# A change to a kernel

A Trainium2 kernel in Tile for eight cores. Each change is traced through the code before it is run; then its result is given, and at the end why.

## The inputs

From the reference program:

~~~python
kernel_name = 'mk_xattn_ffn_d1_seqx_r4_8b2873'
~~~

The reference program's inputs, by name, type and shape, before any split over the cores:

~~~text
x: bfloat16 [32, 128, 256]
ctx_768: bfloat16 [32, 128, 192]
L0_xattn_Wq: bfloat16 [256, 256]
L0_xattn_bq: bfloat16 [256]
L0_xattn_Wk: bfloat16 [192, 256]
L0_xattn_bk: bfloat16 [256]
L0_xattn_Wv: bfloat16 [192, 256]
L0_xattn_bv: bfloat16 [256]
L0_xattn_Wo: bfloat16 [256, 256]
L0_xattn_bo: bfloat16 [256]
L0_ffn_clip_x: bfloat16 [1]
L0_ffn_clip_down: bfloat16 [1]
L0_ffn_w_gate: bfloat16 [704, 256]
L0_ffn_w_up: bfloat16 [704, 256]
L0_ffn_w_down: bfloat16 [256, 704]
~~~

## The kernel

This version passes the check below.

~~~python
import numpy as np
from concourse.libnrt import get_dma_mask_from_physical, logical_to_physical_core_id
import concourse.tile as tile
from concourse import bass, mybir
F32 = mybir.dt.float32
BF16 = mybir.dt.bfloat16
I8 = mybir.dt.int8
AF = mybir.ActivationFunctionType
OP = mybir.AluOpType
AX = mybir.AxisListType
ET = mybir.EngineType
GROUPS = [list(range(8))]
B, T, C, CK, H, D, I = 4, 128, 256, 192, 16, 16, 704
NT = B * T
IR = I // 8
HR = C // 8
MAGIC = 12582912.0
EPS = 1e-5
CLAMP = 10000.0
def input_shard_spec():
    ax = ("core_a", "core_b", "hbm")
    return {
        "x": (ax, None, None),
        "ctx_768": (ax, None, None),
        "L0_ffn_w_gate": (ax, None),
        "L0_ffn_w_up": (ax, None),
        "L0_ffn_w_down": (ax, None),
    }
def kernel(tc, ins, outs):
    nc = tc.nc
    out = outs[0]
    from contextlib import ExitStack
    V, A, P, PE = nc.vector, nc.scalar, nc.gpsimd, nc.tensor
    with ExitStack() as es:
        cst = es.enter_context(tc.sbuf_pool(name="cst", bufs=1))
        sb = es.enter_context(tc.sbuf_pool(name="sb", bufs=1))
        wk = es.enter_context(tc.sbuf_pool(name="wk", bufs=3))
        es.enter_context(tc.manual_schedule(engines={ET.PE, ET.Activation, ET.DVE, ET.Pool, ET.SP}))
        xta = cst.tile([128, B, C], BF16, name="xta")
        xt = [xta[:, 2 * h : 2 * h + 2, :] for h in range(2)]
        ct = [cst.tile([128, 2, CK], BF16, name=f"ct{h}") for h in range(2)]
        wq = cst.tile([128, 2, C], BF16, name="wq")
        bq = cst.tile([1, C], BF16, name="bq")
        wk_ = cst.tile([97, 2, C], BF16, name="wk_")
        wv_ = cst.tile([97, 2, C], BF16, name="wv_")
        wo = cst.tile([128, 2, C], BF16, name="wo")
        bo = cst.tile([128, C], BF16, name="bo")
        clips = cst.tile([1, 2], BF16, name="clips")
        wgu = cst.tile([IR, 2, C], BF16, name="wgu")
        wd = cst.tile([HR, I], BF16, name="wd")
        V.memset(bo[:], 0.0)
        A.dma_start(out=ct[0][:], in_=ins["ctx_768"][0:2].rearrange("b q c -> q b c"))
        nc.sync.dma_start(out=xt[0], in_=ins["x"][0:2].rearrange("b q c -> q b c"))
        nc.sync.dma_start(out=xt[1], in_=ins["x"][2:4].rearrange("b q c -> q b c"))
        A.dma_start(out=wk_[0:96, :, :], in_=ins["L0_xattn_Wk"].rearrange("(t p) n -> p t n", p=96))
        nc.sync.dma_start(out=wk_[96:97, 1, :], in_=ins["L0_xattn_bk"][None, :])
        nc.sync.dma_start(out=wq[:], in_=ins["L0_xattn_Wq"].rearrange("(t p) n -> p t n", p=128))
        nc.sync.dma_start(out=bq[:], in_=ins["L0_xattn_bq"][None, :])
        nc.sync.dma_start(out=wv_[0:96, :, :], in_=ins["L0_xattn_Wv"].rearrange("(t p) n -> p t n", p=96))
        nc.sync.dma_start(out=wv_[96:97, 1, :], in_=ins["L0_xattn_bv"][None, :])
        nc.sync.dma_start(out=ct[1][:], in_=ins["ctx_768"][2:4].rearrange("b q c -> q b c"))
        nc.sync.dma_start(out=wo[:], in_=ins["L0_xattn_Wo"].rearrange("(t p) n -> p t n", p=128))
        nc.sync.dma_start(out=bo[0:1, :], in_=ins["L0_xattn_bo"][None, :])
        A.preload_act_table_set("natural_log_exp_and_others")
        ident = cst.tile([128, 128], BF16, name="ident")
        identf = cst.tile([128, 128], F32, name="identf")
        mask = cst.tile([128, 2], F32, name="mask")
        warm = cst.tile([128, 512], BF16, name="warm")
        eps_t = cst.tile([128, 1], F32, name="eps_t")
        ones_b = cst.tile([1, 256], BF16, name="ones_b")
        ones_k = cst.tile([128, 128], BF16, name="ones_k")
        cT = sb.tile([97, 2, NT], BF16, name="cT")
        Va = sb.tile([128, B, H, D + 1], BF16, name="Va")
        P.memset(ident[:], 0.0)
        P.affine_select(ident[:], ident[:], [[-1, 128]], OP.not_equal, 1.0, 0, 1)
        V.memset(warm[:], 0.0)
        V.memset(cT[96:97, :, :], 1.0)
        V.memset(eps_t[:], EPS)
        mhalf = cst.tile([128, 1], F32, name="mhalf")
        V.memset(mhalf[:], -0.5)
        V.memset(ones_b[:], 1.0)
        P.memset(ones_k[:], 1.0)
        V.tensor_reduce(
            mask[:], ident[:].rearrange("p (g a e) -> p a g e", g=4, a=2), AX.XY, OP.add
        )
        P.memset(Va[:, :, :, D : D + 1], 1.0)
        P.dma_start(out=wgu[:, 0, :], in_=ins["L0_ffn_w_gate"][:, :])
        P.dma_start(out=wgu[:, 1, :], in_=ins["L0_ffn_w_up"][:, :])
        P.dma_start(out=wd[:], in_=ins["L0_ffn_w_down"][:, :])
        P.dma_start(out=clips[:, 0:1], in_=ins["L0_ffn_clip_x"][None, :])
        P.dma_start(out=clips[:, 1:2], in_=ins["L0_ffn_clip_down"][None, :])
        P.tensor_copy(identf[:], ident[:])
        xn = sb.tile([128, B, C], BF16, name="xn")
        xnT = sb.tile([128, 2, NT], BF16, name="xnT")
        QT = sb.tile([128, 2, NT], BF16, name="QT")
        Km = sb.tile([128, 2, 2, NT], BF16, name="Km")
        st1 = sb.tile([128, B, 6], F32, name="st1")
        mv1 = sb.tile([128, B, 2], F32, name="mv1")
        rs1 = sb.tile([128, B], F32, name="rs1")
        qb = sb.tile([128, 2], F32, name="qb")
        kraw = sb.tile([128, 2, 2 * T], BF16, name="kraw")
        def rstd_of(rs, mv):
            A.activation(rs, mv, AF.Ln, bias=eps_t[:])
            A.activation(rs, rs, AF.Exp, scale=-0.5)
        x1 = sb.tile([128, B, C], F32, name="x1")
        xn2 = sb.tile([128, B, C], F32, name="xn2")
        amx = sb.tile([128, B + 1], F32, name="amx")
        wdq = sb.tile([HR, I], BF16, name="wdq")
        msg = sb.tile([128, 4, IR], BF16, name="msg")
        msgd = sb.tile([128, 7, HR], BF16, name="msgd")
        ev = sb.tile([128, 4, 8, IR], BF16, name="ev")
        evd = sb.tile([128, 8, 7, HR], BF16, name="evd")
        P.memset(msgd[:], 0.0)
        krow = cst.tile([1, 2, 128], F32, name="krow")
        xq = sb.tile([128, 2, NT], BF16, name="xq")
        xq8 = sb.tile([128, 2, NT], I8, name="xq8")
        xTs = sb.tile([128, 2, 2 * T], F32, name="xTs")
        hT = sb.tile([128, 6, NT], BF16, name="hT")
        amh = sb.tile([128, 2, 6], F32, name="amh")
        V.memset(amh[:], 0.0)
        psA = es.enter_context(tc.psum_pool(name="psA", bufs=1))
        if True:
            inner = ExitStack()
            pools = {"ST": inner.enter_context(tc.psum_pool(name="psS", bufs=1))}
            def ps(shape, dt, name, tag, bufs):
                return pools.get(tag, psA).tile(shape, dt, name=name, tag=tag, bufs=bufs)
            misc = lambda shape, dt, name: ps(shape, dt, name, "misc", 2)
            def warm_up(n, w, cols=512):
                for _ in range(n):
                    PE.matmul(w[:, 0:cols], lhsT=warm[:, 0:128], rhs=warm[:, 0:cols], start=True, stop=True)
            def ctx_T(h):
                p = misc([96, 2, 2 * T], BF16, "cps")
                for bb in range(2):
                    for kt in range(2):
                        PE.transpose(p[:, kt, bb * T : (bb + 1) * T], ct[h][:, bb, kt * 96 : (kt + 1) * 96], ident[:])
                A.copy(cT[0:96, :, h * 256 : (h + 1) * 256], p[:])
            def k_mm(h, p, t):
                hs = slice(h * 256, (h + 1) * 256)
                cs = slice(t * 128, (t + 1) * 128)
                PE.matmul(p, lhsT=wk_[0:96, 0, cs], rhs=cT[0:96, 0, hs], start=True, stop=False)
                PE.matmul(p, lhsT=wk_[:, 1, cs], rhs=cT[:, 1, hs], start=False, stop=True)
            def k_evac(h, p, t, par, act):
                o = Km[:, t, par, h * 256 : (h + 1) * 256]
                if act:
                    A.activation(o, p, AF.Copy, scale=mask[:, par : par + 1])
                else:
                    V.tensor_scalar(o, p, mask[:, par : par + 1], None, OP.mult)
            def v_mm(h, *tag):
                p = ps([128, 2, C], F32, "vps", *(tag or ("misc", 2)))
                for bb in range(2):
                    ts = slice((2 * h + bb) * T, (2 * h + bb + 1) * T)
                    PE.matmul(p[:, bb, :], lhsT=cT[0:96, 0, ts], rhs=wv_[0:96, 0, :], start=True, stop=False)
                    PE.matmul(p[:, bb, :], lhsT=cT[:, 1, ts], rhs=wv_[:, 1, :], start=False, stop=True)
                return lambda: V.tensor_copy(Va[:, 2 * h : 2 * h + 2, :, 0:D], p[:].rearrange("p b (h d) -> p b h d", d=D))
            def ln1_stats(h, bb):
                V.bn_stats(st1[:, 2 * h + bb, :], xt[h][:, bb, :])
                V.bn_aggr(mv1[:, 2 * h + bb, :], st1[:, 2 * h + bb, :])
            def ln1_rstd(h):
                rstd_of(rs1[:, 2 * h : 2 * h + 2], mv1[:, 2 * h : 2 * h + 2, 1])
            def x_T(h, p, kt):
                for bb in range(2):
                    PE.transpose(p[:, bb * T : (bb + 1) * T], xn[:, 2 * h + bb, kt * 128 : (kt + 1) * 128], ident[:])
            def q_bias():
                p = ps([128, 2], F32, "qbp", "ST", 2)
                for t in range(2):
                    PE.matmul(p[:, t : t + 1], lhsT=bq[:, t * 128 : (t + 1) * 128], rhs=ones_b[:, 0:1], start=True, stop=True)
                V.tensor_scalar(qb[:], p[:], 0.25, None, OP.mult)
            def q_mm(h, p, t):
                hs = slice(h * 256, (h + 1) * 256)
                cs = slice(t * 128, (t + 1) * 128)
                for kt in range(2):
                    PE.matmul(p, lhsT=wq[:, kt, cs], rhs=xnT[:, kt, hs], start=kt == 0, stop=kt == 1)
            U = {}
            def rows(u):
                b, r = divmod(u, 4)
                return slice(b * T, (b + 1) * T), slice(32 * r, 32 * r + 32)
            def scores(p):
                ST = ps([128, 2, 4, T], F32, "ST", "ST", 2)
                for j in range(4):
                    for i in range(2):
                        ts, rs_ = rows(2 * p + i)
                        PE.matmul(
                            ST[:, i, j, :], lhsT=Km[rs_, j // 2, j % 2, ts], rhs=QT[rs_, j // 2, ts], start=True, stop=True
                        )
                U[p] = ST
            def exp(p):
                PT = wk.tile([128, 2, 4, T], BF16, name="PT", bufs=3)
                A.activation(PT[:], U[p][:], AF.Exp)
                U[2 * p, "PT"], U[2 * p + 1, "PT"] = PT[:, 0], PT[:, 1]
            O, X = {}, {}
            recs = sb.tile([128, B, H, 1], F32, name="recs")
            def PV(u):
                b, r = divmod(u, 4)
                if r == 0:
                    bank = ps([128, 512], F32, "O", "O", 2)
                    O[b] = bank[:, 0 : H * (D + 1)].rearrange("p (h d) -> p h d", d=D + 1)
                    U["rest"] = bank[:, 272:512]
                for j in range(4):
                    h = 8 * (j // 2) + 2 * r + (j % 2)
                    PE.matmul(O[b][:, h, :], lhsT=U[u, "PT"][:, j, :], rhs=Va[:, b, h, :], start=True, stop=True)
            def fill(n):
                for _ in range(n):
                    PE.matmul(U["rest"], lhsT=warm[:, 0:128], rhs=warm[:, 0:240], start=True, stop=True)
            def c1_rec(b):
                V.reciprocal(recs[:, b], O[b][:, :, D : D + 1])
            def c1_mul(b):
                On = wk.tile([128, H, D], BF16, name="On")
                V.tensor_tensor(On[:], O[b][:, :, 0:D], recs[:, b].to_broadcast([128, H, D]), OP.mult)
                X.setdefault(b, {})["On"] = On
            def c2(b):
                p = misc([128, 2, T], BF16, "oT_ps")
                On = X[b]["On"][:].rearrange("p h d -> p (h d)")
                for t in range(2):
                    PE.transpose(p[:, t, :], On[:, t * 128 : (t + 1) * 128], ident[:])
                X[b]["oT_ps"] = p
            def c2_copy(b, copy=V.tensor_copy):
                oT = wk.tile([128, 2, T], BF16, name="oT")
                copy(oT[:], X[b]["oT_ps"][:])
                X[b]["oT"] = oT
            def c3a(b):
                xp = ps([128, C], F32, "xp", *(("misc", 2) if b < 3 else ("O", 2)))
                PE.matmul(xp[:], lhsT=ident[:], rhs=xt[b // 2][:, b % 2, :], start=True, stop=False)
                PE.matmul(xp[:], lhsT=ones_k[:], rhs=bo[:], start=False, stop=False)
                X.setdefault(b, {})["xp"] = xp
            def c3b(b):
                for t in range(2):
                    PE.matmul(X[b]["xp"][:], lhsT=X[b]["oT"][:, t, :], rhs=wo[:, t, :], start=False, stop=t == 1)
            def c4_stats(b):
                X[b]["st"] = wk.tile([128, 6], F32, name="st2")
                V.bn_stats(X[b]["st"][:], X[b]["xp"][:])
            def c4_aggr(b):
                X[b]["mv"] = wk.tile([128, 2], F32, name="mv2")
                V.bn_aggr(X[b]["mv"][:], X[b]["st"][:])
            def c4_copy(b, copy=V.tensor_copy):
                copy(x1[:, b, :], X[b]["xp"][:])
            def c4_rstd(b):
                rs2 = wk.tile([128, 1], F32, name="rs2")
                if b < 2:
                    P.tensor_scalar(rs2[:], X[b]["mv"][:, 1:2], EPS, None, OP.add)
                    P.tensor_tensor(rs2[:], rs2[:], mhalf[:], OP.pow)
                else:
                    rstd_of(rs2[:], X[b]["mv"][:, 1:2])
                X[b]["rs"] = rs2
            def c4_nb(b, eng=P):
                nb2 = wk.tile([128, 1], F32, name="nb2")
                eng.tensor_scalar(nb2[:], X[b]["mv"][:, 0:1], -1.0, X[b]["rs"][:], OP.mult, OP.mult)
                X[b]["nb"] = nb2
            def c4_xn2(b):
                P.tensor_scalar(xn2[:, b, :], x1[:, b, :], X[b]["rs"][:], X[b]["nb"][:], OP.mult, OP.add)
            def c4_max(b):
                V.tensor_reduce(amx[:, b : b + 1], xn2[:, b, :], AX.X, OP.max, apply_absolute_value=True)
            W = {}
            am = wk.tile([IR, 3], F32, name="am_w", bufs=1)
            sc = wk.tile([IR, 3], F32, name="sc_w", bufs=1)
            inv = wk.tile([IR, 3], F32, name="inv_w", bufs=1)
            V.memset(am[:], 1.0)
            def w_absmax_gu():
                V.tensor_reduce(am[:, 0:2], wgu[:], AX.X, OP.max, apply_absolute_value=True)
            def w_absmax_d():
                V.tensor_reduce(am[0:HR, 2:3], wd[:], AX.X, OP.max, apply_absolute_value=True)
            def w_scale(c):
                V.tensor_scalar(sc[:, c], am[:, c], 1.0 / 127.0, None, OP.mult)
            def w_inv(c):
                V.reciprocal(inv[:, c], sc[:, c])
            GU, DN = slice(0, 2), slice(2, 3)
            gq = sb.tile([IR, 2, C], BF16, name="gq")
            def w_quant():
                for g in range(2):
                    tmp = wk.tile([IR, C], F32, name="tmp_gu", bufs=2)
                    P.tensor_scalar(tmp[:], wgu[:, g, :], inv[:, g : g + 1], MAGIC, OP.mult, OP.add)
                    P.tensor_scalar(gq[:, g, :], tmp[:], -MAGIC, sc[:, g : g + 1], OP.add, OP.mult)
            def w_quant_d():
                tmp = wk.tile([HR, I], F32, name="tmp_d", bufs=1)
                P.tensor_scalar(tmp[:], wd[:], inv[0:HR, 2:3], MAGIC, OP.mult, OP.add)
                P.tensor_scalar(wdq[:], tmp[:], -MAGIC, sc[0:HR, 2:3], OP.add, OP.mult)
            def w_T():
                p = misc([128, 4, IR], BF16, "wps")
                for g in range(2):
                    for kt in range(2):
                        PE.transpose(p[:, 2 * g + kt, :], gq[:, g, kt * 128 : (kt + 1) * 128], ident[0:IR, 0:IR])
                U["w_T"] = p
            def w_Tcopy():
                V.tensor_copy(msg[:], U["w_T"][:])
            def w_Td():
                p = misc([128, 7, HR], BF16, "wpd")
                for t in range(5):
                    PE.transpose(p[:, t, :], wdq[:, t * 128 : (t + 1) * 128], ident[0:HR, 0:HR])
                for t, ps_ in ((5, slice(0, 64)), (6, slice(64, 128))):
                    PE.transpose(p[ps_, t, :], wdq[:, 640:704], ident[0:HR, 0:HR])
                A.copy(msgd[:, 0:5, :], p[:, 0:5, :])
                for t, ps_ in ((5, slice(0, 64)), (6, slice(64, 128))):
                    A.copy(msgd[ps_, t, :], p[ps_, t, :])
            def w_send():
                with tc.collective(replica_groups=GROUPS, shared_outs=[ev[:]], sems=1) as cc:
                    (r0,) = cc.sems
                    inc = cc.remote_dma_broadcast_einops(ev[:], msg[:], remote_sem=r0, repeat="R p g f -> S p g R f")
                    cc.wait_inc(r0, inc, acquire=[ev[:]])
            def w_send_d():
                with tc.collective(replica_groups=GROUPS, shared_outs=[evd[:]], sems=1) as cc:
                    (r0,) = cc.sems
                    inc = cc.remote_dma_broadcast_einops(evd[:], msgd[:], remote_sem=r0, repeat="R p t f -> S p R t f")
                    cc.wait_inc(r0, inc, acquire=[evd[:]])
            def bn1(b):
                V.bn_stats(st1[:, b, :], xt[b // 2][:, b % 2, :])
            def ag1(b):
                V.bn_aggr(mv1[:, b, :], st1[:, b, :])
            def xn1(b):
                V.tensor_scalar(xn[:, b, :], xt[b // 2][:, b % 2, :], mv1[:, b, 0:1], rs1[:, b : b + 1], OP.subtract, OP.mult)
            wps = ps([128, 2, 512], F32, "warmp", "ST", 2)[:, 0, :]
            warm_up(6, wps)
            cp = [ps([96, 2 * T], BF16, "cps", "O", 2) for _ in range(2)]
            for kt in range(2):
                for bb in range(2):
                    PE.transpose(cp[kt][:, bb * T : (bb + 1) * T], ct[0][:, bb, kt * 96 : (kt + 1) * 96], ident[:])
            warm_up(1, wps)
            ln1_stats(0, 0)
            ln1_stats(0, 1)
            ln1_rstd(0)
            bn1(2)
            A.copy(cT[0:96, 0, 0:256], cp[0][:])
            V.tensor_copy(cT[0:96, 1, 0:256], cp[1][:])
            xn1(0)
            xn1(1)
            bn1(3)
            kp = [ps([128, 2 * T], F32, "kps", "misc", 2) for _ in range(2)]
            k_mm(0, kp[0][:], 0)
            xp_ = [ps([128, 2 * T], BF16, "xps", "O", 2) for _ in range(2)]
            x_T(0, xp_[0], 0)
            x_T(0, xp_[1], 1)
            k_mm(0, kp[1][:], 1)
            k_evac(0, kp[0][:], 0, 0, True)
            V.tensor_copy(xnT[:, 0, 0:256], xp_[0][:])
            q_bias()
            A.copy(xnT[:, 1, 0:256], xp_[1][:])
            k_evac(0, kp[0][:], 0, 1, True)
            k_evac(0, kp[1][:], 1, 0, False)
            ag1(2)
            ag1(3)
            k_evac(0, kp[1][:], 1, 1, False)
            qp = [ps([128, 2 * T], F32, "qps", "O", 2), ps([128, 2 * T], F32, "qps2", "O", 2)]
            for t in range(2):
                q_mm(0, qp[t][:], t)
            A.activation(QT[:, 0, 0:256], qp[0][:], AF.Identity, bias=qb[:, 0:1], scale=0.25)
            V.tensor_scalar(QT[:, 1, 0:256], qp[1][:], 0.25, qb[:, 1:2], OP.mult, OP.add)
            ln1_rstd(1)
            ctx_T(1)
            xn1(2)
            xn1(3)
            kinv = cst.tile([1, 2], F32, name="kinv")
            def k0():
                A.activation(kinv[:], clips[:], AF.Exp, scale=-1.0)
            def k1():
                V.tensor_scalar(kinv[:], kinv[:], 127.0, 127.0, OP.mult, OP.add)
            def k2():
                V.reciprocal(kinv[:], kinv[:])
            def k3():
                V.tensor_copy(krow[:], kinv[:].unsqueeze(2).to_broadcast([1, 2, 128]))
            def run(tab, u):
                for f, *args in tab.get(u, []):
                    f(*args)
            def k_half1():
                p = misc([128, 2, 2 * T], F32, "kps1")
                for t in range(2):
                    k_mm(1, p[:, t, :], t)
                return lambda: A.copy(kraw[:], p[:])
            def k_mask():
                for par in range(2):
                    V.tensor_scalar(Km[:, :, par, 256:512], kraw[:], mask[:, par : par + 1], None, OP.mult)
            def x_half1():
                p = misc([128, 2, 2 * T], BF16, "xps1")
                for kt in range(2):
                    x_T(1, p[:, kt, :], kt)
                V.tensor_copy(xnT[:, :, 256:512], p[:])
            def q_half1():
                p = ps([128, 2, 2 * T], F32, "qps1", "O", 2)
                for t in range(2):
                    q_mm(1, p[:, t, :], t)
                for t in range(2):
                    V.tensor_scalar(QT[:, t, 256:512], p[:, t, :], 0.25, qb[:, t : t + 1], OP.mult, OP.add)
            SPAN = float(int(60.0 / np.log(2.0) * (1 << 23)))
            flag = cst.tile([1, 1], F32, name="flag")
            lmax = cst.tile([128, 1], F32, name="lmax")
            lbits = cst.tile([128, B * H], F32, name="lbits")
            def clip_max():
                V.tensor_scalar(lbits[:], recs[:].rearrange("p b h o -> p (b h o)").bitcast(mybir.dt.int32), float(127 << 23), None, OP.subtract)
                V.tensor_reduce(lmax[:], lbits[:], AX.X, OP.max, apply_absolute_value=True)
            def clip_T():
                X["clip"] = ps([1, 128], F32, "clip_T", "G", 4)
                PE.transpose(X["clip"][:], lmax[:], identf[:])
            def clip_flag():
                V.tensor_reduce(flag[:], X["clip"][:], AX.X, OP.max)
            def clip_load():
                X["bits"] = nc.values_load(
                    flag[:].bitcast(mybir.dt.int32), engines=[ET.PE, ET.Activation, ET.DVE, ET.Pool, ET.SP],
                    skip_runtime_bounds_check_because="any value is fine, it is only compared",
                )
            def clip_attention():
                with tc.If(X["bits"] > int(np.float32(SPAN).view(np.int32))):
                    with tc.For_i(0, B, 1) as b:
                        ts, bs = bass.ds(b * T, T), bass.ds(b, 1)
                        Qb = wk.tile([128, 2, T], BF16, name="Q_c", bufs=1)
                        Kb = wk.tile([128, 2, 2, T], BF16, name="K_c", bufs=1)
                        Vb = wk.tile([128, H, D + 1], BF16, name="V_c", bufs=1)
                        xb = wk.tile([128, C], BF16, name="x_c", bufs=1)
                        V.tensor_copy(Qb[:], QT[:, :, ts])
                        V.tensor_copy(Kb[:], Km[:, :, :, ts])
                        A.copy(Vb[:].unsqueeze(1), Va[:, bs, :, :])
                        A.copy(xb[:].unsqueeze(1), xta[:, bs, :])
                        Ob = wps[:, 0 : H * (D + 1)].rearrange("p (h d) -> p h d", d=D + 1)
                        for r in range(4):
                            rs_ = slice(32 * r, 32 * r + 32)
                            S = misc([128, 4, T], F32, "Sc")
                            for t in range(2):
                                PE.matmul(S[:, 2 * t : 2 * t + 2, :], lhsT=Qb[rs_, t, :], rhs=Kb[rs_, t, :, :], start=True, stop=True)
                            Sc = wk.tile([128, 4, T], F32, name="Sc_s", bufs=1)
                            V.tensor_scalar(Sc[:], S[:], CLAMP, -CLAMP, OP.min, OP.max)
                            m = wk.tile([128, 4], F32, name="m_c", bufs=1)
                            V.tensor_reduce(m[:], Sc[:], AX.X, OP.max, negate=True)
                            Pc = wk.tile([128, 4, T], BF16, name="Pc", bufs=1)
                            for j in range(4):
                                A.activation(Pc[:, j, :], Sc[:, j, :], AF.Exp, bias=m[:, j : j + 1])
                            pT = misc([128, 4, T], BF16, "pT")
                            for j in range(4):
                                PE.transpose(pT[:, j, :], Pc[:, j, :], ident[:])
                            PT = wk.tile([128, 4, T], BF16, name="PTc", bufs=1)
                            A.copy(PT[:], pT[:])
                            for j in range(4):
                                h = 8 * (j // 2) + 2 * r + (j % 2)
                                PE.matmul(Ob[:, h, :], lhsT=PT[:, j, :], rhs=Vb[:, h, :], start=True, stop=True)
                        rec = wk.tile([128, H, 1], F32, name="rec_c", bufs=1)
                        V.reciprocal(rec[:], Ob[:, :, D : D + 1])
                        On = wk.tile([128, H, D], BF16, name="On_c", bufs=1)
                        V.tensor_tensor(On[:], Ob[:, :, 0:D], rec[:].to_broadcast([128, H, D]), OP.mult)
                        p = misc([128, 2, T], BF16, "oTc")
                        for t in range(2):
                            PE.transpose(p[:, t, :], On[:].rearrange("p h d -> p (h d)")[:, t * 128 : (t + 1) * 128], ident[:])
                        oT = wk.tile([128, 2, T], BF16, name="oT_c", bufs=1)
                        A.copy(oT[:], p[:])
                        xp = misc([128, C], F32, "xpc")
                        PE.matmul(xp[:], lhsT=ident[:], rhs=xb[:], start=True, stop=False)
                        PE.matmul(xp[:], lhsT=ones_k[:], rhs=bo[:], start=False, stop=False)
                        for t in range(2):
                            PE.matmul(xp[:], lhsT=oT[:, t, :], rhs=wo[:, t, :], start=False, stop=t == 1)
                        st = wk.tile([128, 6], F32, name="st_c", bufs=1)
                        V.bn_stats(st[:], xp[:])
                        mv = wk.tile([128, 2], F32, name="mv_c", bufs=1)
                        V.bn_aggr(mv[:], st[:])
                        rs, nb = X[3]["rs"], X[3]["nb"]
                        rstd_of(rs[:], mv[:, 1:2])
                        V.tensor_scalar(nb[:], mv[:, 0:1], -1.0, rs[:], OP.mult, OP.mult)
                        V.tensor_scalar(xn2[:, bs, :], xp[:].unsqueeze(1), rs[:], nb[:], OP.mult, OP.add)
                        V.tensor_reduce(amx[:, bs], xn2[:, bs, :], AX.X, OP.max, apply_absolute_value=True)
                        A.copy(x1[:, bs, :], xp[:].unsqueeze(1))
                    V.tensor_copy(amx[:, 4:5], amx[:, 3:4])
                    V.tensor_copy(X[3]["xp"][:], x1[:, 3, :])
                    for b in range(3):
                        xn2_T(b)
            def va1_copy():
                U["va1"]()
            LATE = {
                1: [(c1_rec, 0), (c1_mul, 0), (va1_copy,)],
                2: [(c2, 0), (w_T,), (c2_copy, 0), (w_Tcopy,), (w_send,)],
                3: [(c3a, 0), (c3b, 0), (c1_rec, 1), (c1_mul, 1), (c4_stats, 0), (c4_copy, 0), (c4_aggr, 0)],
                4: [(c4_rstd, 0), (c4_nb, 0), (c4_xn2, 0), (c2, 1), (c2_copy, 1), (k1,)],
                5: [(c3a, 1), (c3b, 1), (c1_rec, 2), (c1_mul, 2), (k2,), (c4_stats, 1), (c4_aggr, 1)],
                6: [(c4_rstd, 1), (c4_nb, 1)],
            }
            w_absmax_gu()
            scores(0)
            scores(1)
            va0 = v_mm(0, "O", 2)
            x_half1()
            w_scale(GU)
            w_inv(GU)
            w_quant()
            va0()
            k0()
            exp(0)
            kraw_ = k_half1()
            q_half1()
            scores(2)
            for p in range(8):
                if p:
                    exp(p)
                    if p < 6:
                        scores(p + 2)
                if p == 1:
                    kraw_()
                    k_mask()
                PV(2 * p)
                PV(2 * p + 1)
                if p >= 2:
                    fill(1)
                if p == 1:
                    U["va1"] = v_mm(1)
                run(LATE, p)
            inner.close()
            pools["G"] = es.enter_context(tc.psum_pool(name="psG", bufs=1))
            xT = [ps([128, 2, 2 * T], F32, "xT", "G", 4) for _ in range(2)]
            wps = ps([128, 512], F32, "warmp", "G", 4)
            def xn2_T(b):
                for t in range(2):
                    PE.transpose(xT[b // 2][:, t, (b % 2) * T : (b % 2 + 1) * T], xn2[:, b, t * 128 : (t + 1) * 128], identf[:])
            def c4_xn2_act(b):
                A.activation(xn2[:, b, :], X[b]["xp"][:], AF.Identity, bias=X[b]["nb"][:], scale=X[b]["rs"][:])
            c2(2)
            c3a(2)
            c2_copy(2, A.copy)
            c3b(2)
            c3a(3)
            c4_copy(1, A.copy)
            c4_xn2(1)
            c1_rec(3)
            c1_mul(3)
            c4_max(0)
            c4_stats(2)
            c4_aggr(2)
            c2(3)
            c2_copy(3, A.copy)
            xn2_T(0)
            c4_rstd(2)
            c4_nb(2)
            c4_xn2_act(2)
            c3b(3)
            clip_max()
            c4_max(1)
            clip_T()
            xn2_T(1)
            warm_up(2, wps)
            c4_stats(3)
            clip_flag()
            c4_aggr(3)
            c4_rstd(3)
            mm = wk.tile([128, 2], F32, name="mm", bufs=1)
            V.tensor_reduce(mm[:, 0:1], X[3]["xp"][:], AX.X, OP.max)
            V.tensor_reduce(mm[:, 1:2], X[3]["xp"][:], AX.X, OP.min)
            c4_nb(3)
            clip_load()
            c4_max(2)
            V.tensor_scalar(amx[:, 3:5], mm[:], X[3]["mv"][:, 0:1], X[3]["rs"][:], OP.subtract, OP.mult)
            c4_copy(2, A.copy)
            xn2_T(2)
            warm_up(2, wps)
            clip_attention()
        def max_send(am, nm, behind):
            mine = cst.tile([1, 1], F32, name="mine" + nm)
            every = cst.tile([1, 8], F32, name="every" + nm)
            a1 = cst.tile([128, 1], F32, name="a1" + nm)
            V.tensor_reduce(a1[:], am, AX.X, OP.max, apply_absolute_value=True)
            behind()
            p1 = ps([1, 128], F32, "p1", "O", 2)
            PE.transpose(p1[:], a1[:], identf[:])
            V.tensor_reduce(mine[:], p1[:], AX.X, OP.max)
            with tc.collective(replica_groups=GROUPS, shared_outs=[every[:]], sems=1) as cc:
                (recv,) = cc.sems
                inc = cc.remote_dma_broadcast_einops(every[:], mine[:], remote_sem=recv, repeat="R p f -> S p (R f)")
                cc.wait_inc(recv, inc, acquire=[every[:]])
            return every
        def max_scale(every, k, nm):
            p2 = ps([128, 8], F32, "p2", "O", 2)
            PE.matmul(p2[:], lhsT=k, rhs=every[:], start=True, stop=True)
            s = cst.tile([128, 1], F32, name="s" + nm)
            inv = cst.tile([128, 1], F32, name="inv" + nm)
            V.tensor_reduce(s[:], p2[:], AX.X, OP.max)
            V.reciprocal(inv[:], s[:])
            return s, inv
        def behind_x():
            c4_xn2_act(3)
            A.preload_act_table(AF.Silu)
        everyx = max_send(amx[:], "x", behind_x)
        k3()
        warm_up(2, wps)
        V.tensor_copy(xTs[:], xT[0][:])
        c4_copy(3)
        xn2_T(3)
        warm_up(2, wps)
        sx, invx = max_scale(everyx, krow[:, 0, :], "x")
        warm_up(5, wps)
        V.tensor_scalar(xq8[:, :, 0:256], xTs[:], invx[:], None, OP.mult)
        V.tensor_copy(xq[:, :, 0:256], xq8[:, :, 0:256])
        A.activation(xq8[:, :, 256:512], xT[1][:], AF.Copy, scale=invx[:])
        A.copy(xq[:, :, 256:512], xq8[:, :, 256:512])
        w_absmax_d()
        w_scale(DN)
        w_inv(DN)
        w_quant_d()
        hmin = wk.tile([128, NT], BF16, name="hmin", bufs=1)
        if True:
            def cols(t):
                return slice(0, NT if t < 5 else 2 * T)
            def h_min(t):
                n = cols(t)
                V.tensor_scalar(hmin[:, n], hT[:, t, n], 1.0, None, OP.mult, OP.min, accum_out=amh[:, 1, t : t + 1])
            for t in range(6):
                n = cols(t)
                G = ps([128, NT], F32, "G", "G", 4)
                Up = ps([128, NT], F32, "Up", *(("O", 2) if t % 4 < 2 else ("misc", 2)))
                halves = (slice(0, 256), slice(256, 512))
                if t == 0:
                    pieces = [(slice(0, 128), hs, hs, slice(0, 128)) for hs in halves]
                elif t < 5:
                    pieces = [(slice(0, 128), n, n, slice(t * 128, (t + 1) * 128))]
                else:
                    pieces = [(slice(64 * k, 64 * k + 64), n, hs, slice(640, 704)) for k, hs in enumerate(halves)]
                for g, Pt in ((0, G), (1, Up)):
                    for po, fo, hs, isl in pieces:
                        for kt in range(2):
                            PE.matmul(
                                Pt[po, fo], lhsT=ev[:, 2 * g + kt, :, :].rearrange("p r f -> p (r f)")[:, isl],
                                rhs=xq[:, kt, hs], start=kt == 0, stop=kt == 1,
                            )
                sg = wk.tile([128, NT], F32, name="sg")
                A.activation(sg[:, n], G[:, n], AF.Silu, scale=sx[:])
                V.tensor_tensor_reduce(
                    hT[:, t, n], Up[:, n], sg[:, n], sx[:], -3.0e38, OP.mult, OP.max, accum_out=amh[:, 0, t : t + 1]
                )
                if t != 1:
                    h_min(max(t - 1, 0))
                if t == 3:
                    w_Td()
                    w_send_d()
            h_min(5)
        ot = sb.tile([128, B, C], BF16, name="ot")
        every = sb.tile([128, 8, B, C], BF16, name="every")
        hq8 = sb.tile([128, 6, NT], I8, name="hq8")
        hq = sb.tile([128, 6, NT], BF16, name="hq")
        if True:
            wps = ps([128, 512], F32, "warmp", "G", 4)
            warm_up(7, wps)
            everyh = max_send(amh[:].rearrange("p a t -> p (a t)"), "h", lambda: None)
            warm_up(3, wps)
            sh, invh = max_scale(everyh, krow[:, 1, :], "h")
            warm_up(5, wps)
            yps = {}
            def quant(b, t0, t1):
                ts = slice(b * T, (b + 1) * T)
                V.tensor_scalar(hq8[:, t0:t1, ts], hT[:, t0:t1, ts], invh[:], None, OP.mult)
            def conv(copy, b, t0, t1):
                ts = slice(b * T, (b + 1) * T)
                copy(hq[:, t0:t1, ts], hq8[:, t0:t1, ts])
            def down(b, order):
                yps[b] = ps([128, C], F32, "yp", *(("O", 2) if b < 2 else ("misc", 2)))
                for k, t in enumerate(order):
                    ts, w = (slice(b * T, (b + 1) * T), t) if t < 5 else (slice(b % 2 * T, (b % 2 + 1) * T), 5 + b // 2)
                    PE.matmul(yps[b][:], lhsT=hq[:, t, ts], rhs=evd[:, :, w, :], start=k == 0, stop=k == 5)
            def result(b):
                V.scalar_tensor_tensor(ot[:, b, :], yps[b][:], sh[:], x1[:, b, :], OP.mult, OP.add)
            quant(0, 0, 3)
            conv(A.copy, 0, 0, 2)
            conv(A.copy, 0, 2, 3)
            quant(0, 3, 6)
            conv(V.tensor_copy, 0, 3, 6)
            down(0, range(6))
            quant(1, 0, 6)
            conv(A.copy, 1, 0, 3)
            conv(A.copy, 1, 3, 6)
            down(1, range(6))
            result(0)
            for b in (2, 3):
                quant(b, 0, 5)
                conv(A.copy, b, 0, 5)
                down(b, range(6))
                result(b - 1)
            result(3)
            out_b = out.rearrange("(r b) q c -> b q r c", b=B)
            with tc.collective(replica_groups=GROUPS, shared_outs=[every[:]], sems=B) as cc:
                for arm in tc.SwitchCoreId([ET.Pool, ET.SP], n=128):
                    r = arm.logical % 8
                    phys = [logical_to_physical_core_id(arm.logical - r + k, arm.node_id_4) for k in range(8)]
                    masks = [get_dma_mask_from_physical(p, phys[0]) for p in phys]
                    if r == 0:
                        cc.wait_entry_barrier(synchronizes=[])
                    for b in range(B):
                        if r:
                            cc.remote_dma(
                                every[:, r, b, :], ot[:, b, :], remote_sem=cc.sems[b],
                                pid=phys[0] % 8, routing_id=arm.pa.rid, dma_engine_mask=masks[r],
                            )
                        else:
                            inc = sum(bin(m).count("1") for m in masks[1:])
                            if b < 3:
                                for k in ((0, 1), (2,), (3,))[b]:
                                    nc.sync.dma_start(out=out[k], in_=ot[:, k, :])
                            cc.wait_inc(cc.sems[b], inc, acquire=[every[:, :, b, :]])
                            nc.sync.dma_start(out=out_b[b][:, 1:8, :], in_=every[:, 1:8, b, :])
~~~

## The check

Each version is built for the chip and then run in the instruction-level simulator with its race detector on. The run must end, and the outputs must be finite and agree with the reference within bounds. A version can fail by a data race, a semaphore race, a deadlock, NaN or inf, wrong values, a read of memory that it has not written, or a refusal by the build. The simulator fills memory that was never written with NaN and refuses most reads of bytes that still belong to an earlier tile. Tile gives a tile its slot at its first write; tiles of one tag take their slots in the order in which the code first writes them, while other ready work may be reordered; a deadlock over slots is found when the kernel is built.

## Change 1, to the kernel above

~~~diff
--- before.py
+++ after.py
@@ -256,8 +256,13 @@
             V.memset(am[:], 1.0)
             def w_absmax_gu():
                 V.tensor_reduce(am[:, 0:2], wgu[:], AX.X, OP.max, apply_absolute_value=True)
+            wf = wk.tile([HR, I // 2], BF16, name="wf", bufs=1)
+            def w_fold_d():
+                for n in (I // 2, I // 4, I // 8):
+                    src = wd if n == I // 2 else wf
+                    P.tensor_tensor(wf[:, 0:n], src[:, 0:n], src[:, n : 2 * n], OP.abs_max)
             def w_absmax_d():
-                V.tensor_reduce(am[0:HR, 2:3], wd[:], AX.X, OP.max, apply_absolute_value=True)
+                V.tensor_reduce(am[0:HR, 2:3], wf[:, 0 : I // 8], AX.X, OP.max, apply_absolute_value=True)
             def w_scale(c):
                 V.tensor_scalar(sc[:, c], am[:, c], 1.0 / 127.0, None, OP.mult)
             def w_inv(c):
@@ -287,9 +292,9 @@
                     PE.transpose(p[:, t, :], wdq[:, t * 128 : (t + 1) * 128], ident[0:HR, 0:HR])
                 for t, ps_ in ((5, slice(0, 64)), (6, slice(64, 128))):
                     PE.transpose(p[ps_, t, :], wdq[:, 640:704], ident[0:HR, 0:HR])
-                A.copy(msgd[:, 0:5, :], p[:, 0:5, :])
+                V.tensor_copy(msgd[:, 0:5, :], p[:, 0:5, :])
                 for t, ps_ in ((5, slice(0, 64)), (6, slice(64, 128))):
-                    A.copy(msgd[ps_, t, :], p[ps_, t, :])
+                    V.tensor_copy(msgd[ps_, t, :], p[ps_, t, :])
             def w_send():
                 with tc.collective(replica_groups=GROUPS, shared_outs=[ev[:]], sems=1) as cc:
                     (r0,) = cc.sems
@@ -459,7 +464,7 @@
                 U["va1"]()
             LATE = {
                 1: [(c1_rec, 0), (c1_mul, 0), (va1_copy,)],
-                2: [(c2, 0), (w_T,), (c2_copy, 0), (w_Tcopy,), (w_send,)],
+                2: [(c2, 0), (w_T,), (c2_copy, 0), (w_Tcopy,), (w_send,), (w_absmax_d,), (w_scale, DN), (w_inv, DN), (w_quant_d,)],
                 3: [(c3a, 0), (c3b, 0), (c1_rec, 1), (c1_mul, 1), (c4_stats, 0), (c4_copy, 0), (c4_aggr, 0)],
                 4: [(c4_rstd, 0), (c4_nb, 0), (c4_xn2, 0), (c2, 1), (c2_copy, 1), (k1,)],
                 5: [(c3a, 1), (c3b, 1), (c1_rec, 2), (c1_mul, 2), (k2,), (c4_stats, 1), (c4_aggr, 1)],
@@ -473,6 +478,7 @@
             w_scale(GU)
             w_inv(GU)
             w_quant()
+            w_fold_d()
             va0()
             k0()
             exp(0)
@@ -569,9 +575,10 @@
             A.preload_act_table(AF.Silu)
         everyx = max_send(amx[:], "x", behind_x)
         k3()
-        warm_up(2, wps)
+        w_Td()
+        w_send_d()
+        warm_up(1, wps)
         V.tensor_copy(xTs[:], xT[0][:])
-        c4_copy(3)
         xn2_T(3)
         warm_up(2, wps)
         sx, invx = max_scale(everyx, krow[:, 0, :], "x")
@@ -580,17 +587,15 @@
         V.tensor_copy(xq[:, :, 0:256], xq8[:, :, 0:256])
         A.activation(xq8[:, :, 256:512], xT[1][:], AF.Copy, scale=invx[:])
         A.copy(xq[:, :, 256:512], xq8[:, :, 256:512])
-        w_absmax_d()
-        w_scale(DN)
-        w_inv(DN)
-        w_quant_d()
+        c4_copy(3)
         hmin = wk.tile([128, NT], BF16, name="hmin", bufs=1)
+        hmin2 = wk.tile([128, NT], BF16, name="hmin2", bufs=1)
         if True:
             def cols(t):
                 return slice(0, NT if t < 5 else 2 * T)
             def h_min(t):
                 n = cols(t)
-                V.tensor_scalar(hmin[:, n], hT[:, t, n], 1.0, None, OP.mult, OP.min, accum_out=amh[:, 1, t : t + 1])
+                V.tensor_scalar(hmin2[:, n], hT[:, t, n], 1.0, None, OP.mult, OP.min, accum_out=amh[:, 1, t : t + 1])
             for t in range(6):
                 n = cols(t)
                 G = ps([128, NT], F32, "G", "G", 4)
@@ -614,11 +619,11 @@
                 V.tensor_tensor_reduce(
                     hT[:, t, n], Up[:, n], sg[:, n], sx[:], -3.0e38, OP.mult, OP.max, accum_out=amh[:, 0, t : t + 1]
                 )
-                if t != 1:
-                    h_min(max(t - 1, 0))
-                if t == 3:
-                    w_Td()
-                    w_send_d()
+                if 1 <= t <= 3:
+                    P.tensor_tensor(hmin[:], hT[:, 0, :] if t == 1 else hmin[:], hT[:, t, :], OP.min)
+                if t == 4:
+                    h_min(4)
+                    V.tensor_reduce(amh[:, 1, 0:1], hmin[:], AX.X, OP.min)
             h_min(5)
         ot = sb.tile([128, B, C], BF16, name="ot")
         every = sb.tile([128, 8, B, C], BF16, name="every")
~~~

### Trace

1. Hunks in order.
- `wf` [32, 352] BF16 (pool `wk`, one buffer) and `w_fold_d`, three Pool `abs_max` operations; `w_absmax_d` reads `wf[:, 0:88]` instead of `wd`.
- The `w_Td` copies of `p` (tag "misc") into `msgd` go from `A` to `V`.
- `LATE[2]` gains `w_absmax_d`, `w_scale`, `w_inv`, `w_quant_d` (`am`, `sc`, `inv`, `tmp_d`, `wdq`).
- `w_fold_d()` follows `w_quant()`.
- After `max_send` for x: `w_Td()`, `w_send_d()`, one warm-up fewer, and `c4_copy(3)` leaves.
- `c4_copy(3)` lands after the `xq` work, where the four d-weight calls are removed; `hmin2` is added, and `h_min` writes it.
- In the t loop, Pool accumulates `hmin` for t = 1, 2, 3; V does `h_min(4)` and a reduce at t = 4; the old `h_min` calls, `w_Td` and `w_send_d` go.

2. Fold by hand: I = 704. Trip n = 352: `src` is `wd`, `wf[0:352]` = abs_max of columns 0:352 and 352:704. Trip n = 176: `wf[0:176]` from `wf[0:176]` and `wf[176:352]`. Trip n = 88: `wf[0:88]` from 0:88 and 88:176. All 704 columns reach 88 slots, and `wf` is written before it is read. The output coincides exactly with input 0 and is disjoint from input 1, so no element is overwritten before its own read. Each core keeps its own partitions, and Tile adds the waits between the trips. The maximum is over BF16 values with sign dropped, so no rounding enters; the later absolute reduce is exact.

3. Is the Pool operation legal? Operands are SBUF, 32 partitions, one start partition, which respects the rule that GpSimd cannot access PSUM. Whether `OP.abs_max` is accepted by Pool `tensor_tensor`: the Trainium skill does not say. The kernel already uses `OP.pow` in a Pool `tensor_tensor`, which shows the ALU choice is broad but does not prove this opcode. This remains a residual risk.

4. Scale chain. `w_absmax_d` writes `am[0:32, 2:3]`; `V.memset(am[:], 1.0)` filled all 88 rows, so `w_scale(DN)` and `w_inv(DN)` read written bytes. V order at p = 2 is `c2_copy`, `w_Tcopy`, absmax, scale, inv. The absmax waits for the Pool fold, queued after `w_quant` and depending on `wd` only. `w_T` already needs `gq` from `w_quant`, so V was already waiting on Pool there. `w_quant_d` on Pool follows `w_send`; its inputs are on V and need nothing later on Pool. Even if the wait in `w_send` sits on Pool, every core sends before it waits, and the send does not need `w_quant_d`. No cycle.

5. `w_Td` moved and its copies changed engine. PE needs `wdq`, produced at p = 2. The tile is "misc" with two slots. Before it, `xp` of b = 2 is last read by `c4_copy(2, A.copy)`, and the tiles in `clip_attention` are consumed inside it. So a slot is free. The V reads: `p[:, 0:5, :]` is full; `p[0:64, 5]` and `p[64:128, 6]` are exactly the transposed halves, and unwritten halves are never read. VectorE may read BF16 in PSUM at an element-aligned address, as the Trainium skill's page on PSUM states. `msgd` halves that are not copied hold zeros from `P.memset(msgd[:], 0.0)`. The destination is SBUF, so the narrow-PSUM-write rule does not apply.

6. Does the collective order change? Before: w, x, d, h, output. After: w, x, d, h, output. Each has its own `tc.collective` context, semaphore and shared output; `evd` has no earlier reader or writer. All cores take the same order. `w_send_d` needs V's three copies, queued after `k3`, which needs no remote data. V then reaches `max_scale`, which needs `every` from x; x was sent before. No waiting ring appears.

7. `c4_copy(3)` moved later: does tag "O" deadlock? First writes: `O[2]`, `O[3]`, `xp` of 3, `p1`, `p2`, then `Up` for t = 0 and 1, with two slots. `xp` takes the slot of `O[2]`, freed by `c1_mul(2)`. `p1` takes that of `O[3]`, freed by `c1_mul(3)`. At `p2`, `xp` is still held, since `c4_copy(3)` comes later on V than the reduce of `p2`. If slots rotated strictly, `p2` would wait for `xp`, whose release is behind V's reduce of `p2`: a cycle.

8. Tile allocates from a pool of free slots, though, not by a fixed rotation. `p1` has its last reader in `V.tensor_reduce(mine[:], p1[:], AX.X, OP.max)`, ahead of `p2` in V's order and independent of `p2`. So that slot is free at `p2`'s first write, and the cycle does not form. At t = 0, `p2` is released by the reduce into `s`, and `xp` by `c4_copy(3)`, both before the loop. `Up` for t = 0 and 1 fits.

9. Values of `x1[:, 3, :]`. The rare branch still writes `x1` for b = 3 and copies it to `X[3]["xp"]`; the later copy restores the same value. `behind_x` only reads `xp`. The first reader of `x1[:, 3, :]` afterwards is `result(3)`. Nothing else reads it in between.

10. Minimum of h. t = 0: no Pool work. t = 1: `hmin = min(hT0, hT1)`, all 512 columns, since `cols` is NT below 5. t = 2 and 3 fold in `hT2`, `hT3`, in place elementwise. t = 4: `h_min(4)` fills `amh[:, 1, 4]`, and the reduce of `hmin` fills `amh[:, 1, 0]`. After the loop `h_min(5)` covers 256 columns. `amh[:, 1, 1:4]` stay 0 from `V.memset(amh[:], 0.0)`, harmless under an absolute maximum. All six tiles are covered, as before.

11. Races on the new buffers: `hmin` is written by Pool and read by V, with a tracked dependency; `hmin2` is V only, so h_min's scratch does not share bytes with Pool's accumulator. The removed `h_min` calls carried no semaphores by hand. The reduce writes FP32, so no low-precision accumulation arises. SBUF growth is 704 + 1024 bytes; small.

12. ScalarE: removed copies do not touch a table; `A.copy` and `AF.Copy` remain filler in every set. The shorter warm-up writes only `wps`, and what it writes is never read for a result.

13. Weighing: the riskiest change is the held `xp` slot across `p2`, closed by `p1` being released through the `mine` reduce. The second is acceptance of `abs_max` on Pool, not settled by any printed line. No race, unwritten read or value change was found, so the forecast is a pass.

Verdict before the run: it passes the check (chance of passing: 77 in 100).

### Result

The version was refused by the build.

~~~text
AssertionError: tensor_tensor on nc.gpsimd: abs_max with in0 dt.bfloat16, in1 dt.bfloat16 and out dt.bfloat16 has no Pool-engine datapath: with a floating-point out the Pool engine runs only pow, or add, subtract and mult on floating-point inputs (neuron-cc: NCC_IBIR766 "the Pool engine only supports pow/add/subtract/mult for float TensorTensor", or NCC_IXCG966 / NCC_IXCG083 when in0 is a 32- or 64-bit integer); use nc.vector.tensor_tensor
~~~

## Trying a fix

The message refuses `abs_max` on `nc.gpsimd` with both inputs and the output in `bfloat16`. In a `tensor_tensor` with a floating-point output Pool runs only pow, or add, subtract and mult on floating-point inputs. The added line in `w_fold_d`, `P.tensor_tensor(wf[:, 0:n], ...)`, is that call, and `wf` and `wd` are BF16. Step 3 left the opcode open; the `OP.pow` it leaned on is one of the few accepted. The t loop repeats the slip: the added `P.tensor_tensor(hmin[:], ...)` uses `OP.min` on BF16, which the same rule excludes, although the build stopped earlier. A repair has to supply an engine that runs both operations. VectorE is the one the message names, and moving only these two calls keeps the fold, the early d-weight send and the single reduce of `hmin`.

~~~diff
--- before.py
+++ after.py
@@ -261,5 +261,5 @@
                 for n in (I // 2, I // 4, I // 8):
                     src = wd if n == I // 2 else wf
-                    P.tensor_tensor(wf[:, 0:n], src[:, 0:n], src[:, n : 2 * n], OP.abs_max)
+                    V.tensor_tensor(wf[:, 0:n], src[:, 0:n], src[:, n : 2 * n], OP.abs_max)
             def w_absmax_d():
                 V.tensor_reduce(am[0:HR, 2:3], wf[:, 0 : I // 8], AX.X, OP.max, apply_absolute_value=True)
@@ -621,5 +621,5 @@
                 )
                 if 1 <= t <= 3:
-                    P.tensor_tensor(hmin[:], hT[:, 0, :] if t == 1 else hmin[:], hT[:, t, :], OP.min)
+                    V.tensor_tensor(hmin[:], hT[:, 0, :] if t == 1 else hmin[:], hT[:, t, :], OP.min)
                 if t == 4:
                     h_min(4)
~~~

Both refused operations leave Pool, and the remaining Pool arithmetic was accepted before. On V the fold waits only for the DMA of `wd`, issued earlier, so no cycle arises. The `hmin` operations follow the V writes of `hT`. In-place outputs coincide exactly with input 0, no tile is added, and input partitions start at 0. The remaining risk is a second fault behind the refusal, in the held `xp` slot or the moved `w_send_d`; recounting finds none. Chance of passing: 83 in 100.

The patched version stopped with an error in the simulator.

~~~text
concourse.bass_interp.WorkerFailure: Worker process crashed during simulation: 1 (exit code 1), 2 (exit code 1), 3 (exit code 1), 4 (exit code 1), 5 (exit code 1), 6 (exit code 1), 7 (exit code 1), 8 (exit code 1)
Worker 1 raised NotImplementedError: DVE TensorTensor wait:S[DMASW2_88]>=16 out=[dt.bfloat16@wf_195_set:[[352, 32], [1, 352]]] in=[dt.bfloat16@wd_116_set:[[704, 32], [1, 352]], dt.bfloat16@wd_116_set+352:[[704, 32], [1, 352]]] op=AluOpType.abs_max  update:S[DVE_88]++1 layer=timed_kernel: abs_max has no VectorE implementation on trn2 (neuron-cc rejects it); use GpSimd
(The other workers' errors are in this exception's `raised`, and on stderr.)
~~~

### A second try, on top of the first

The build's refusal is gone, but the first patch fell short: moving `abs_max` to V, as that message advised, only exchanged one missing implementation for another. Worker 1 raised `NotImplementedError` for the DVE TensorTensor writing `wf` with 352 columns from `wd` at offsets 0 and +352, the first trip. Workers 2 to 8 also crashed; their errors are not printed, likely the same call. Pool refuses the opcode for floating point and VectorE does not have it, so no choice of engine cures a tensor-tensor `abs_max`. A repair has to form magnitudes from accepted operations. Since |w| is the larger of w and -w, Pool can multiply `wd` by -1.0 into a full-width `wf`; V then takes `OP.max` with `wd` and folds by `OP.max`. The `OP.min` fold of `hmin` uses no `abs_max`.

~~~diff
--- before.py
+++ after.py
@@ -257,10 +257,11 @@
             def w_absmax_gu():
                 V.tensor_reduce(am[:, 0:2], wgu[:], AX.X, OP.max, apply_absolute_value=True)
-            wf = wk.tile([HR, I // 2], BF16, name="wf", bufs=1)
+            wf = wk.tile([HR, I], BF16, name="wf", bufs=1)
             def w_fold_d():
+                P.tensor_scalar(wf[:], wd[:], -1.0, None, OP.mult)
+            def w_absmax_d():
+                V.tensor_tensor(wf[:], wf[:], wd[:], OP.max)
                 for n in (I // 2, I // 4, I // 8):
-                    src = wd if n == I // 2 else wf
-                    V.tensor_tensor(wf[:, 0:n], src[:, 0:n], src[:, n : 2 * n], OP.abs_max)
-            def w_absmax_d():
+                    V.tensor_tensor(wf[:, 0:n], wf[:, 0:n], wf[:, n : 2 * n], OP.max)
                 V.tensor_reduce(am[0:HR, 2:3], wf[:, 0 : I // 8], AX.X, OP.max, apply_absolute_value=True)
             def w_scale(c):
~~~

No `abs_max` call remains. Negating BF16 is exact, `wf` becomes |w| over all 704 columns, and three folds carry their maximum into columns 0:88, so the scale is unchanged. Pool fills `wf` before V reads it, and V's folds at p = 2 wait for nothing that needs them. The tile grows by 704 bytes per partition. What remains is a fault behind the crash, in the moved send or the late release of `xp`. Chance of passing: 85 in 100.

The patched version passed the check.

The run confirms that the patched version passes the check; it was not run on a chip. The patch cures the fault for the check. It gives up the Pool folds and Pool minimum: V now runs four operations before the absolute reduce. V could instead reduce `wd` directly. Try 1's "an engine that runs both operations" is false of VectorE for `abs_max`, and its "recounting finds none" missed that. Its "Both refused operations" overstates: `OP.min` on Pool was never run alone. Try 2 guessed the other workers' errors.

## Why change 1 failed

The first rule comes from the build's message: a Pool `tensor_tensor` with a floating-point output runs only pow, or add, subtract and mult on floating-point inputs. The second comes from the simulator, which names a VectorE TensorTensor with `AluOpType.abs_max` as having no implementation on trn2. So neither engine takes that operation on these BF16 tiles.

Before the change these lines were protected because the only Pool `tensor_tensor` used `OP.pow`, and the weight maximum came from a Vector `tensor_reduce` with `apply_absolute_value=True`.

On a chip. The build refuses this version, so no program exists and nothing reaches a chip.

The trace in hindsight. Step 3 went wrong. It left the acceptance of `OP.abs_max` on Pool unsettled and then let "the ALU choice is broad" stand on one example, `OP.pow`. One accepted operation says nothing about another. Step 13 then ranked this behind a slot question that steps 7 and 8 had already closed.

Step 10 checked the values of the `OP.min` accumulation and step 11 its ordering, but neither asked whether Pool runs `min` on BF16.

Step 2 says that the output coincides exactly with input 0. That holds for the trips n = 176 and 88; in the first trip the output is `wf` and both inputs are `wd`, so there is no overlap at all and its conclusion stands.

Step 4 allowed for a wait in `w_send` that sits on Pool, which does no harm to its conclusion; `cc.wait_inc` by default executes nothing and holds later accesses to `ev`. Step 5 named `xp` of b = 2 and the tiles of `clip_attention` before `w_Td`, but left out `oT_ps` of `c2(3)`, which also uses "misc" and is freed by `c2_copy(3, A.copy)`; its conclusion that a slot is free holds.

To carry over. When a change adds a Pool `tensor_tensor` with a floating-point output, check its operation against the message's list of pow, add, subtract and mult, at every such line; one operation accepted elsewhere does not vouch for `abs_max` or `min`. Before moving the operation to another engine, check that this engine has it too.
